# A change to a kernel

A Trainium2 kernel in Tile. Each change is traced through the code before it is run; then its result is given, and at the end why.

## The inputs

The reference program's inputs, by name, type and shape:

~~~text
L0_attn_x: float32 [8, 256, 128]
L0_attn_Wq: float32 [1024, 128]
L0_attn_Wk: float32 [1024, 128]
L0_attn_Wv: float32 [2048, 128]
L0_attn_Wb: float32 [16, 128]
L0_attn_Wa: float32 [16, 128]
L0_attn_A_log: float32 [16]
L0_attn_dt_bias: float32 [16]
L0_attn_Wo: float32 [128, 2048]
L0_attn_conv_q: float32 [1024, 4]
L0_attn_conv_k: float32 [1024, 4]
L0_attn_conv_v: float32 [2048, 4]
L0_ffn_weight: float32 [128, 128]
L1_attn_wq: float32 [128, 128]
L1_attn_wk: float32 [32, 128]
L1_attn_wv: float32 [32, 128]
L1_attn_wo: float32 [128, 128]
L1_ffn_Wr: float32 [8, 128]
L1_ffn_Wg: float32 [8, 512, 128]
L1_ffn_Wu: float32 [8, 512, 128]
L1_ffn_Wd: float32 [8, 128, 512]
~~~

## The kernel

This version passes the check below. Parts that the changes do not touch are left out, as marked.

~~~python
from contextlib import ExitStack
import numpy as np
import concourse.bass as bass
import concourse.tile as tile
from concourse import mybir
from concourse._compat import with_exitstack
F32 = mybir.dt.float32
I32 = mybir.dt.int32
AF = mybir.ActivationFunctionType
ALU = mybir.AluOpType
AX = mybir.AxisListType
PSUM = bass.MemoryType.PSUM
DRAM = bass.MemoryType.DRAM
P = 128
B, T, D = 8, 256, 128
NT = B * T // P
H, DK, DV, KW = 16, 64, 128, 4
C = 64
NC = T // C
NPR = H // 2
HP = NPR // 2
NH = NPR // HP
S32 = 32
NKV, GS, HD = 4, 4, 8
E, DFF = 8, 512
NF = DFF // P
TS = T // P
LISTS = (12, 4)
NEG = -1e30
C_ID, C_LE, C_GT, C_ONE, C_CAUSAL = 0, 1, 2, 3, 4
C_LE64 = C_CAUSAL + 2
N_CONST = C_LE64 + 1
def constants():
    r = np.arange(P)
    row, col = r[:, None], r[None, :]
    same = row // C == col // C
    c = np.zeros((P, N_CONST, P), np.float32)
# ... lines 38 to 47 stand in the diff
    eye = np.tile(np.eye(S32, dtype=np.float32).reshape(1, S32, S32), (P, 1, 1))
    return c, eye
L_LT, L_ONE, L_IOTA = 0, P, 2 * P
L_ID = L_IOTA + P
L_TRI = L_ID + NT
L_CUT = L_TRI + 2 * E * E
N_LISTS = L_CUT + NT
def lists():
    c = np.zeros((P, N_LISTS), np.float32)
    r = np.arange(P)
# ... lines 58 to 60 left out
    c[:, L_ID : L_ID + NT] = P * np.arange(NT)[None, :] + r[:, None]
    e = np.arange(E)
    c[:, L_TRI : L_TRI + 2 * E * E] = np.stack([e[None, :] < e[:, None], e[None, :] <= e[:, None]]).reshape(-1)
    c[:, L_CUT : L_CUT + NT] = P * np.arange(NT)
    return c
def in_turns(*parts):
    parts = list(parts)
    while parts:
        for part in list(parts):
            try:
                next(part)
            except StopIteration:
                parts.remove(part)
        yield
@with_exitstack
def block_kernel(ctx: ExitStack, tc: tile.TileContext, a, out):
    nc = tc.nc
    mm = nc.tensor.matmul
    cp = ctx.enter_context(tc.tile_pool(name="const", bufs=1))
    x_in = a["x"].rearrange("(n p) d -> p n d", p=P)
    x_out = out.rearrange("(n p) d -> p n d", p=P)
    dram = ctx.enter_context(tc.tile_pool(name="dram", bufs=1, space=DRAM))
    x1 = dram.tile([P, NT, D], F32, name="x1")
    xTd = dram.tile([P, NT * P], F32, name="xTd")
    cst = cp.tile([P, N_CONST, P], F32, name="cst")
    nc.scalar.dma_start(cst, a["cst"])
    wab = cp.tile([P, 2, 2 * NPR], F32, name="wab")
    nc.scalar.dma_start(wab, a["wab"].rearrange("d p g i -> d p (g i)"))
    gate = cp.tile([P, 2, NPR], F32, name="gate")
    for j, name in enumerate(("A_log", "dt_bias")):
        for par in range(2):
            nc.scalar.dma_start(gate[C * par : C * par + C, j, :], a[name][par].partition_broadcast(C))
    conv = cp.tile([P, 32, KW], F32, name="conv")
# ... lines 94 to 100 stand in the diff
    epsln = cp.tile([P, 1], F32, name="epsln")
    nc.gpsimd.memset(epsln, 1e-5)
    def over_heads(m):
        return m.unsqueeze(1).to_broadcast([P, 4, P])
    def over_cols(v, n=P):
        return v.unsqueeze(2).to_broadcast([P, v.shape[1], n])
    def layernorm(x, xn, sp, tag):
        n = x.shape[1]
        st = sp.tile([P, n, 6], F32, tag="ln_st", name=f"st{tag}")
        mv = sp.tile([P, n, 2], F32, tag="ln_mv", name=f"mv{tag}")
        rstd = sp.tile([P, n], F32, tag="ln_rstd", name=f"rstd{tag}")
# ... lines 112 to 119 left out
    wp = gx.enter_context(tc.tile_pool(name="g_w", bufs=1))
    NBC = B * NC
    shape = [P, NBC, NPR]
    la = wp.tile(shape, F32, name="la")
    beta = wp.tile(shape, F32, name="beta")
    pin = wp.tile(shape, F32, name="pin")
    dec = wp.tile(shape, F32, name="dec")
    pend = wp.tile(shape, F32, name="pend")
    wo = wp.tile([P, H, D], F32, name="wo")
    with tc.tile_pool(name="g_ln", bufs=2) as lp, tc.tile_pool(name="g_lp", bufs=4, space=PSUM) as pp:
        x = lp.tile([P, NT, D], F32, name="x", bufs=1)
        xT = lp.tile([P, NT * P], F32, name="xT", bufs=1)
# ... lines 132 to 134 left out
        for q in range(4):
            cols = slice(512 * q, 512 * (q + 1))
            xn = lp.tile([P, 4, D], F32, tag="ln_xn", name=f"xna{q}")
            layernorm(x[:, 4 * q : 4 * q + 4, :], xn, lp, f"a{q}")
            ps = pp.tile([P, 4, P], F32, tag="ps", name=f"lnpsa{q}")
            for j in range(4):
                nc.tensor.transpose(ps[:, j, :], xn[:, j, :], ident)
            nc.scalar.copy(xT[:, cols], ps.rearrange("p n t -> p (n t)"))
            nc.sync.dma_start(xTd[:, cols], xT[:, cols])
        ps = pp.tile([P, NBC, 2 * NPR], F32, tag="ps", name="gateps")
        for t in range(NBC):
            for par in range(2):
                rows = slice(C * par, C * par + C)
                mm(ps[rows, t, :], xT[:, t * C : (t + 1) * C], wab[:, par, :], start=True, stop=True)
        z = lp.tile(shape, F32, tag="rla", name="gate_z")
        e = lp.tile(shape, F32, tag="dm", name="gate_e")
        u = lp.tile(shape, F32, tag="rla", name="gate_u")
        r = lp.tile(shape, F32, tag="dm", name="gate_r")
        negA = wp.tile([P, NPR], F32, name="negA")
        def over_chunks(v):
            return v.unsqueeze(1).to_broadcast(shape)
        nc.vector.tensor_tensor(z, ps[:, :, 0:NPR], over_chunks(gate[:, 1, :]), ALU.add)
        nc.scalar.activation(beta, ps[:, :, NPR : 2 * NPR], AF.Exp, scale=-1.0)
        nc.vector.tensor_scalar(beta, beta, 1.0, None, ALU.add)
# ... lines 159 to 161 left out
        nc.scalar.activation(e, e, AF.Exp)
        nc.scalar.activation(negA, gate[:, 0, :], AF.Exp)
        nc.vector.tensor_scalar(negA, negA, -1.0, None, ALU.mult)
        nc.vector.tensor_scalar(u, e, 1.0, None, ALU.add)
        nc.vector.scalar_tensor_tensor(e, u, -1.0, e, ALU.add, ALU.subtract)
        nc.vector.reciprocal(r, u)
        nc.vector.tensor_tensor(e, e, r, ALU.mult)
        nc.scalar.activation(u, u, AF.Ln)
# ... lines 170 to 176 stand in the diff
    with (
        gx,
        tc.tile_pool(name="g_s", bufs=2) as sp,
        tc.tile_pool(name="g_b", bufs=2) as bp,
        tc.tile_pool(name="g_g", bufs=2) as gp,
# ... lines 182 to 188 stand in the diff
        for m in mts:
            nc.gpsimd.memset(m, 0.0)
        def projected(xT, step, i0, i1, dst, tag):
# ... lines 192 to 198 stand in the diff
                nc.scalar.activation(y[:, j, :], ps[:, j, :], AF.Copy, scale=conv[:, i, KW - 1 : KW])
                for s in range(1, KW):
                    nc.vector.scalar_tensor_tensor(
                        y[:, j, s:],
                        ps[:, j, : T - s],
                        conv[:, i, KW - 1 - s : KW - s],
                        y[:, j, s:],
                        ALU.mult,
                        ALU.add,
                    )
# ... lines 209 to 214 stand in the diff
            nc.vector.tensor_scalar(bits, src.bitcast(I32), 1, None, ALU.logical_shift_right)
            nc.vector.tensor_scalar(bits, bits, -1.0, float(0x5F3759DF), ALU.mult, ALU.add)
            for _ in range(3):
                nc.vector.tensor_tensor(t, dst, dst, ALU.mult)
                nc.vector.scalar_tensor_tensor(t, t, -0.5, src, ALU.mult, ALU.mult)
# ... lines 220 to 225 stand in the diff
            xT = bp.tile([P, T], F32, tag="xT", name=f"xT{b}")
# ... lines 227 to 239 stand in the diff
                for s in range(2):
                    for c in range(NC):
                        for h in range(2):
                            mm(
                                nps[rows(h), s, c, :],
                                nr[:, s, c * C : (c + 1) * C],
                                pick[:, h, :],
# ... lines 247 to 249 left out
                hs = slice(n * HP, (n + 1) * HP)
                nc.vector.tensor_scalar(nrm[:, :, :, hs], nps, 1e-12, None, ALU.max)
            return xT, nrm
        def values(b, xT, vt, rn):
            for i in range(NPR):
                vT = sp.tile([P, NC, 2, C], F32, tag="vT", name=f"vT{b}_{i}")
                dst = vT.rearrange("p c h t -> p h c t")
                projected(xT, NPR + i, 2 * NPR + 2 * i, 2 * NPR + 2 * i + 1, dst, f"v{b}_{i}")
                ps = pa.tile([P, NC, DV], F32, tag="pa", name=f"vps{b}_{i}")
                for c in range(NC):
                    nc.tensor.transpose(ps[:, c, :], vT[:, c].rearrange("p h t -> p (h t)"), ident)
                nc.vector.tensor_tensor(vt[i // HP][:, :, i % HP, :], ps, over_cols(rn[:, :, i], DV), ALU.mult)
        def chunks(b, kq, nrm, mt):
            bc = slice(b * NC, (b + 1) * NC)
            small = [P, NC, NPR]
            r2 = bp.tile(small, F32, tag="r2", name=f"r2{b}")
            rn = bp.tile(small, F32, tag="rn", name=f"rn{b}")
            rsqrt(rn, nrm[:, 0], f"k{b}")
            nc.vector.tensor_tensor(r2, rn, rn, ALU.mult)
            nbr = bp.tile(small, F32, tag="nbr", name=f"nbr{b}")
            nc.vector.scalar_tensor_tensor(nbr, beta[:, bc], -1.0, r2, ALU.mult, ALU.mult)
            nbp = bp.tile(small, F32, tag="nbp", name=f"nbp{b}")
# ... lines 272 to 278 stand in the diff
                cols = slice(c * C, (c + 1) * C)
                rla = gp.tile([P, NPR, C], F32, tag="rla", name=f"rla{tag}", bufs=1)
                nc.gpsimd.tensor_tensor(
                    rla,
                    le64.unsqueeze(1).to_broadcast([P, NPR, C]),
                    over_cols(la[:, b * NC + c, :], C),
                    ALU.mult,
                )
                ps = pb.tile([P, NPR, C], F32, tag="ps", name=f"G{tag}")
                mm(ps, gt, rla, start=True, stop=True)
                dm = gp.tile([P, NPR, C], F32, tag="dm", name=f"dm{tag}")
                nc.scalar.activation(dm, ps, AF.Exp)
                dz = gp.tile([P, NPR, C], F32, tag="dz", name=f"dz{tag}", bufs=1)
                nc.gpsimd.tensor_tensor(dz, dm, le64.unsqueeze(1).to_broadcast([P, NPR, C]), ALU.mult)
                for n in range(NH):
                    ps = pb.tile([P, HP, 2, C], F32, tag="ps", name=f"kk{tag}_{n}")
                    for i in range(HP):
# ... lines 296 to 303 stand in the diff
                    hs = slice(n * HP, (n + 1) * HP)
                    nc.vector.tensor_tensor(nlt[:, n, c], ps[:, :, 0, :], dm[:, hs], ALU.mult)
                    at[c, n] = bp.tile([P, HP, C], F32, tag="at", name=f"at{tag}_{n}", bufs=16)
# ... lines 307 to 320 stand in the diff
            nbd = gp.tile([P, S32], F32, tag="nbd", name=f"nbd{b}", bufs=1)
            raw = dp.tile([4, NC * NPR, S32, S32], F32, tag="raw", name=f"raw{b}")
            for k in range(4):
                ks = slice(S32 * k, S32 * k + S32)
                nc.sync.dma_start(nbd[ks], nbT[:, ks])
                js = slice(S32 * (k % 2), S32 * (k % 2) + S32)
                nc.sync.dma_start(
                    raw[k].rearrange("b j t -> j b t"), nlt[ks, :, :, :, js].rearrange("j n c i t -> j (n c i) t")
                )
            nb = gp.tile([P, S32, S32], F32, tag="nb", name=f"nb{b}", bufs=1)
            nc.sync.dma_start(nb, raw.rearrange("k b j t -> (k b) j t"))
            nc.gpsimd.tensor_tensor(nb, nb, nbd.unsqueeze(1).to_broadcast([P, S32, S32]), ALU.mult)
            md = gp.tile([P, S32, S32], F32, tag="md", name=f"md{b}", bufs=1)
            nc.sync.dma_start(md, a["eye"])
            tmp = gp.tile([P, S32 * S32 // 4], F32, tag="tmp", name=f"tmp{b}", bufs=1)
            for s in range(S32 - 1):
                n, m = s + 1, S32 - 1 - s
# ... lines 338 to 343 left out
                )
                nc.gpsimd.tensor_tensor(md[:, :n, s + 1 :], md[:, :n, s + 1 :], to, ALU.add)
            inv = dp.tile([4, NC * NPR, S32, S32], F32, tag="inv", name=f"inv{b}")
            nc.sync.dma_start(inv.rearrange("k b j t -> (k b) j t"), md)
            for k in range(4):
                js = slice(S32 * (k % 2), S32 * (k % 2) + S32)
                nc.sync.dma_start(
# ... lines 351 to 362 stand in the diff
                            mm(
                                ps[quad(h, 1), c, i],
                                nlt[quad(h, 0), n, c, i, S32:],
                                m00[quad(h, 0), n, c, i],
                                start=True,
                                stop=True,
                            )
                xs = gp.tile([P, NC, HP, S32], F32, tag="xs", name=f"xs{b}_{n}")
                for h in range(2):
                    q1 = quad(h, 1)
# ... lines 373 to 379 stand in the diff
                            mm(
                                ps[quad(h, 0), c, i],
                                xs[quad(h, 1), c, i],
                                mt[quad(h, 1), n, c, i, S32:],
                                start=True,
                                stop=True,
                            )
# ... lines 387 to 470 stand in the diff
                            nc.scalar.activation(o[:, i], o[:, i], AF.Copy, scale=rs[:, c, h : h + 1])
                        ps = pp.tile([P, HP, P], F32, tag="ps", name=f"oTps{b}_{c}_{n}")
                        for i in range(HP):
                            nc.tensor.transpose(ps[:, i, :], o[:, i, :], ident)
                        oT[par, n] = gp.tile([P, HP, P], F32, tag="oT", name=f"oT{b}_{c}_{n}", bufs=3)
                        nc.vector.tensor_copy(oT[par, n], ps)
                    for h in range(2 * HP):
                        for par in range(2):
                            mm(
                                yps[rows(par), :],
                                oT[par, n][:, h // 2, rows(h % 2)],
                                wo[:, 2 * HP * n + h, :],
# ... lines 483 to 489 stand in the diff
            if b < B:
                kq = [bp.tile([P, HP, 2, T], F32, tag="kq", name=f"kq{b}_{n}", bufs=4) for n in range(NH)]
                xT, nrm = channels(b, kq)
                mt = mts[b % 2]
                parts = chunks(b, kq, nrm, mt)
# ... lines 495 to 500 stand in the diff
    with (
        tc.tile_pool(name="t_w", bufs=1) as wp,
        tc.tile_pool(name="t_s", bufs=2) as sp,
        tc.tile_pool(name="t_pp", bufs=4, space=PSUM) as pp,
        tc.tile_pool(name="t_p2", bufs=2, space=PSUM) as p2,
    ):
        xb = [wp.tile([P, TS, D], F32, name=f"x{b}") for b in range(B)]
        for b in range(B):
            nc.sync.dma_start(xb[b], x1[:, TS * b : TS * b + TS, :])
        wf = wp.tile([P, D], F32, name="wf")
# ... lines 511 to 517 left out
        wo1 = wp.tile([P, D], F32, name="wo1")
# ... lines 519 to 528 left out
        for q in range(4):
            cols = slice(q * E * DFF // 4, (q + 1) * E * DFF // 4)
            nc.sync.dma_start(wg[:, cols], a["wg"][:, cols])
            nc.sync.dma_start(wu[:, cols], a["wu"][:, cols])
            nc.sync.dma_start(wd[:, cols], a["wd"][:, cols])
        sgn = wp.tile([P, D], F32, name="sgn")
        neg = wp.tile([P, D], F32, name="neg")
# ... lines 536 to 539 left out
        def normed(x, tag):
            xn = sp.tile([P, TS, D], F32, tag="xn", name=f"xn{tag}", bufs=3)
            layernorm(x, xn, sp, tag)
            ps = pp.tile([P, TS, P], F32, tag="ps", name=f"lnps{tag}")
            for j in range(TS):
                nc.tensor.transpose(ps[:, j, :], xn[:, j, :], ident)
            xT = sp.tile([P, T], F32, tag="xT", name=f"xT{tag}", bufs=3)
            nc.scalar.copy(xT, ps.rearrange("p n t -> p (n t)"))
            return xn, xT
        def scores(b, j, m0, nk, qT, kT):
            hb = GS // nk
            pss = [p2.tile([P, 2, hb, nk * P], F32, tag="p2", name=f"sc{b}_{j}_{m0}_{i}") for i in range(NKV // 2)]
            for g in range(NKV):
                rows = slice(32 * g, 32 * g + 32)
                mm(
                    pss[g // 2][:, g % 2],
                    qT[rows, j * P : (j + 1) * P],
                    kT[rows, m0 : m0 + hb, : nk * P],
# ... lines 558 to 561 left out
        def softmax(b, j, m0, nk, pss, den):
            hb = GS // nk
            mask = causal[:, (2 - nk) * P :]
            low = sp.tile([P, NKV, hb], F32, tag="low", name=f"low{b}_{j}_{m0}")
            aT = []
            for g in range(NKV):
                tag = f"{b}_{j}_{m0}_{g}"
                sc = sp.tile([P, hb, nk * P], F32, tag="scs", name=f"scs{tag}", bufs=6)
                for m in range(hb):
                    lo = low[:, g, m : m + 1]
                    nc.vector.tensor_tensor_reduce(
                        sc[:, m], pss[g // 2][:, g % 2, m], mask, -(HD**-0.5), -NEG, ALU.add, ALU.min, lo
# ... lines 574 to 577 left out
                tp = pp.tile([P, nk, hb, P], F32, tag="ps", name=f"tp{tag}")
                for k in range(nk):
                    for m in range(hb):
                        nc.tensor.transpose(tp[:, k, m, :], sc[:, m, k * P : (k + 1) * P], ident)
                aT.append(sp.tile([P, nk, hb, P], F32, tag="aT", name=f"aT{tag}", bufs=16))
                if g % 2:
                    nc.vector.tensor_copy(aT[g], tp)
                else:
                    nc.scalar.copy(aT[g], tp)
            return aT
        def context(b, j, nk, aT, va, den, x):
            hb = GS // nk
            av = pp.tile([P, P], F32, tag="ps", name=f"av{b}_{j}")
            for k in range(nk):
                for m in range(GS):
                    for g in range(NKV):
                        mm(
# ... lines 595 to 603 left out
            rows = sp.tile([P, NKV * GS, HD], F32, tag="rden", name=f"rden{b}_{j}")
            nc.gpsimd.tensor_copy(rows, den.rearrange("p g m -> p (g m)").unsqueeze(2).to_broadcast([P, NKV * GS, HD]))
            db = pp.tile([P, P], F32, tag="ps", name=f"db{b}_{j}")
            mm(db, rows.rearrange("p h d -> p (h d)"), ident, start=True, stop=True)
            nc.vector.tensor_tensor(cx, db, cx, ALU.mult)
            ps = pp.tile([P, D], F32, tag="ps", name=f"ao{b}_{j}")
            mm(ps, cx, wo1, start=True, stop=True)
            nc.vector.tensor_tensor(x[:, j, :], ps, x[:, j, :], ALU.add)
        def attention(b):
            x = xb[b]
            _, xT = normed(x, f"f{b}")
            ps = pp.tile([P, TS, D], F32, tag="ps", name=f"sl{b}")
# ... lines 616 to 619 left out
            _, xT = normed(x, f"t{b}")
            qT = sp.tile([P, T], F32, tag="qT", name=f"qT{b}")
            kT = sp.tile([P, GS, T], F32, tag="kT", name=f"kT{b}")
            ps = pp.tile([P, T], F32, tag="ps", name=f"q1_{b}")
# ... lines 624 to 626 left out
                ps = pp.tile([P, 2, T], F32, tag="ps", name=f"k1_{b}_{i}")
# ... lines 628 to 632 left out
            ps = pp.tile([P, TS, NKV, HD], F32, tag="ps", name=f"v1_{b}")
# ... lines 634 to 640 left out
            parts = [(j, m0, j + 1) for j in range(TS) for m0 in range(0, GS, GS // (j + 1))]
# ... lines 642 to 659 left out
        def route(b, seg):
            xn, xT = normed(xb[b], f"e{b}")
            n = slice(TS * b - seg.t0, TS * b - seg.t0 + TS)
            nc.sync.dma_start(seg.xn.rearrange("(n p) d -> p n d", p=P)[:, n, :], xn)
            ps = pp.tile([P, TS, E], F32, tag="ps", name=f"lg{b}")
# ... lines 665 to 667 left out
        def choose(seg):
# ... lines 669 to 671 left out
            def one(name):
# ... lines 673 to 702 left out
        def make_lists(seg):
            s, n, kt, hit = seg.s, seg.n, seg.kt, seg.hit
# ... lines 705 to 712 left out
            lt, one, iota = (lc[:, i : i + P] for i in (L_LT, L_ONE, L_IOTA))
            ps = pp.tile([P, n + 1, E], F32, tag="ps", name=f"place{s}")
# ... lines 715 to 726 left out
            tiles = tmp("tiles", [E])
# ... lines 728 to 735 left out
            first = tmp("first", [2, E])
# ... lines 737 to 762 left out
            ps = pp.tile([P, kt], F32, tag="ps", name=f"token{s}")
# ... lines 764 to 782 left out
        def experts(seg):
            s = seg.s
            def rows(k):
                tag = f"{s}_{k}"
                xs = sp.tile([P, D], F32, tag="xs", name=f"xs{tag}", bufs=8)
                nc.gpsimd.indirect_dma_start(
                    out=xs,
                    out_offset=None,
                    in_=seg.xn,
                    in_offset=bass.IndirectOffsetOnAxis(ap=seg.tok[:, k : k + 1], axis=0),
                )
                ps = pp.tile([P, P], F32, tag="ps", name=f"xsT{tag}")
                nc.tensor.transpose(ps, xs, ident)
                xsT = sp.tile([P, P], F32, tag="xsT", name=f"xsT{tag}", bufs=3)
                nc.scalar.copy(xsT, ps)
                ev = nc.values_load(
                    seg.ex[0:1, k : k + 1],
                    engines=[mybir.EngineType.PE],
                    min_val=0,
                    max_val=E - 1,
                    skip_runtime_bounds_check_because="at most E - 1 by the minimum that was taken",
                )
                return k, ev, xsT
            def hidden(k, ev, xsT):
                tag = f"{s}_{k}"
                ps = p2.tile([P, 2, DFF], F32, tag="p2", name=f"gu{tag}")
                for i, w in enumerate((wg, wu)):
                    mm(ps[:, i], xsT, w[:, bass.ds(ev * DFF, DFF)], start=True, stop=True)
                h = sp.tile([P, NF, P], F32, tag="h", name=f"h{tag}", bufs=3)
# ... lines 812 to 815 left out
            def output(k, ev, h):
                tag = f"{s}_{k}"
                ps = pp.tile([P, NF, P], F32, tag="ps", name=f"hTp{tag}")
                for f in range(NF):
                    nc.tensor.transpose(ps[:, f, :], h[:, f, :], ident)
                hT = sp.tile([P, NF, P], F32, tag="hT", name=f"hT{tag}", bufs=3)
                nc.scalar.copy(hT, ps)
                ps = pp.tile([P, D], F32, tag="ps", name=f"o{tag}")
                for f in range(NF):
                    mm(ps, hT[:, f, :], wd[:, bass.ds(ev * DFF + f * D, D)], start=(f == 0), stop=(f == NF - 1))
                y = sp.tile([P, D], F32, tag="y", name=f"y{tag}", bufs=4)
                nc.vector.tensor_copy(y, ps)
                nc.sync.dma_start(seg.ys[k * P : (k + 1) * P, :], y)
            stage = {}
            for i in range(seg.kt + 2):
                if i < seg.kt:
                    stage[i] = rows(i)
                if 0 <= i - 1 < seg.kt:
                    stage[i - 1] = hidden(*stage[i - 1])
                if 0 <= i - 2:
                    output(*stage.pop(i - 2))
                yield
            seg.done = True
        def combine(seg, after=None):
            at = seg.at
            if after is not None:
                at = wp.tile([P, 2 * seg.n], I32, name=f"at_late{seg.s}")
                nc.vector.scalar_tensor_tensor(
                    seg.pl, after.tokf[:, 0:1].to_broadcast([P, 2 * seg.n]), 0.0, seg.pl, ALU.mult, ALU.add
                )
                nc.vector.tensor_copy(at, seg.pl)
            for i in range(seg.n):
                b, j = divmod(seg.t0 + i, TS)
                for c in range(2):
                    y = sp.tile([P, D], F32, tag="yg", name=f"yg{b}_{j}_{c}", bufs=8)
                    nc.gpsimd.indirect_dma_start(
# ... lines 852 to 854 left out
                        in_offset=bass.IndirectOffsetOnAxis(ap=at[:, c * seg.n + i : c * seg.n + i + 1], axis=0),
                    )
                    xt = xb[b][:, j, :]
                    nc.vector.scalar_tensor_tensor(xt, y, seg.w[:, c, i : i + 1], xt, ALU.mult, ALU.add)
                nc.sync.dma_start(x_out[:, seg.t0 + i, :], xb[b][:, j, :])
                yield
        segs, t0 = [], 0
        for n in LISTS:
            segs.append(Tokens(t0, n))
            t0 += n
        def listed(i):
            seg = segs[i]
            yield from choose(seg)
            yield from make_lists(seg)
            parts = [experts(seg)]
            if i:
                while not segs[i - 1].done:
                    yield
                parts.append(combine(segs[i - 1], seg))
            yield from in_turns(*parts)
            if i + 1 == len(segs):
                yield from combine(seg)
        todo, active, hold = list(range(B)), [], 0
        lists_left = list(range(len(segs)))
        while todo or active:
            if todo and hold <= 0 and sum(b is not None for b, _ in active) < 2:
                active.append((todo[0], attention(todo.pop(0))))
                hold = 3
            hold -= 1
            for b, part in list(active):
                left = [next(part, part) for _ in range(3 if b is None else 1)]
# ... lines 886 to 888 left out
                if b is None:
# ... lines 890 to 892 left out
                if TS * (b + 1) == seg.t0 + seg.n:
                    active.append((None, listed(lists_left.pop(0))))
def kernel(**inputs):
    import concourse.bacc as bacc
    from concourse.bass_utils import run_bass_kernel_spmd
    i = {k: np.asarray(v) for k, v in inputs.items()}
    def t(m):
        return np.swapaxes(m, -1, -2)
    wk1 = np.zeros((D, GS, NKV, GS, HD), np.float32)
# ... lines 902 to 907 stand in the diff
        "eye": eye,
# ... lines 909 to 920 stand in the diff
        ).transpose(1, 0, 2, 3),
        "wo": t(i["L0_attn_Wo"]).reshape(H, DV, D).transpose(1, 0, 2),
        "wf": t(i["L0_ffn_weight"]),
        "wq1": t(i["L1_attn_wq"]),
        "wk1": wk1.reshape(D, GS, P),
        "wv1": t(i["L1_attn_wv"]),
        "wo1": t(i["L1_attn_wo"]),
        "lists": lists(),
        "wr": t(i["L1_ffn_Wr"]),
        "rank": np.tile(np.arange(E, 0, -1, dtype=np.float32), (P, 1)),
        "wg": t(i["L1_ffn_Wg"]).transpose(1, 0, 2).reshape(D, E * DFF),
        "wu": t(i["L1_ffn_Wu"]).transpose(1, 0, 2).reshape(D, E * DFF),
        "wd": t(i["L1_ffn_Wd"]).reshape(E, NF, P, D).transpose(2, 0, 1, 3).reshape(P, E * DFF),
    }
    arrays = {f"in_{k}": np.ascontiguousarray(v) for k, v in arrays.items()}
    nc = bacc.Bacc("TRN2", target_bir_lowering=False, num_devices=1)
    aps = {
        k[3:]: nc.dram_tensor(k, v.shape, mybir.dt.from_np(v.dtype), kind="ExternalInput").ap()
        for k, v in arrays.items()
    }
    out = nc.dram_tensor("out_x", (B * T, D), F32, kind="ExternalOutput").ap()
# ... lines 942 to 944 left out
    return r.results[0]["out_x"].reshape(B, T, D)
~~~

## The check

Each version is built for the chip and then run in the instruction-level simulator with its race detector on. The run must end, and the outputs must be finite and agree with the reference within bounds. A version can fail by a data race, a semaphore race, a deadlock, NaN or inf, wrong values, a read of memory that it has not written, or a refusal by the build. The simulator fills memory that was never written with NaN and refuses most reads of bytes that still belong to an earlier tile. Tile gives a tile its slot at its first write; tiles of one tag take their slots in the order in which the code first writes them, while other ready work may be reordered; a deadlock over slots is found when the kernel is built. The race detector takes semaphore waits and drains, with what follows from them, as order. Queue order serves between TensorE's matmuls and transposes, except in the row-tile case below; on another engine it does not order a compute instruction's write after an earlier compute instruction's read, whatever the distance. It also counts as data races, when nothing orders them, two engines on one PSUM bank and 32-partition quadrant, reads included; two matmuls from different row tiles of one tiling mode into one bank and quadrant; and two Pool instructions in which different Q7 cores both read or both write the same 16 partitions, the cores being counted from each operand's start partition. A wait on an engine's compute instruction covers its earlier compute instructions. Most reads of SBUF or PSUM bytes last written under another tensor's name are refused, padding included.

## Change 1, to the kernel above

~~~diff
--- before.py
+++ after.py
@@ -38,10 +38,10 @@
     c[:, C_ID] = row == col
     c[:, C_LE] = same & (row <= col)
     c[:, C_GT] = same & (row > col)
-    c[:, C_ONE] = same
+    c[:, C_ONE] = 1 - same
     c[:, C_CAUSAL + 1] = np.where(col <= row, 0.0, NEG)
     c[:, C_LE64, :C] = row % C <= col[:, :C]
-    c[:, C_LE64, C : C + 2] = r[:, None] // C == np.arange(2)
+    c[:, C_LE64, C : C + 2] = r[:, None] // C == 1 - np.arange(2)
     for h in range(2):
         for i in range(HP):
             c[S32 * i + h, C_LE64, C + S32 + HP * h + i] = 1.0
@@ -94,7 +94,7 @@
     nc.sync.dma_start(conv, a["conv"])
     def const(i):
         return cst[:, i, :]
-    ident, le, gt, ones = const(C_ID), const(C_LE), const(C_GT), const(C_ONE)
+    ident, le, gt, cross = const(C_ID), const(C_LE), const(C_GT), const(C_ONE)
     le64 = const(C_LE64)[:, :C]
     heads = const(C_LE64)[:, C : C + S32]
     pick = const(C_LE64)[:, C + S32 : C + S32 + 2 * HP].rearrange("p (h i) -> p h i", h=2)
@@ -170,7 +170,7 @@
         nc.vector.tensor_tensor(u, u, e, ALU.subtract)
         nc.vector.scalar_tensor_tensor(u, z, 0.0, u, ALU.max, ALU.add)
         nc.vector.tensor_tensor(la, u, over_chunks(negA), ALU.mult)
-        for lhsT, dst, name in ((le, pin, "pin"), (gt, dec, "dec"), (ones, pend, "pend")):
+        for lhsT, dst, name in ((le, pin, "pin"), (gt, dec, "dec"), (cross, pend, "pend")):
             ps = pp.tile(shape, F32, tag="ps", name=f"{name}ps")
             mm(ps, lhsT, la, start=True, stop=True)
             nc.scalar.activation(dst, ps, AF.Exp)
@@ -182,7 +182,7 @@
         tc.tile_pool(name="g_d", bufs=2, space=DRAM) as dp,
         tc.tile_pool(name="g_pa", bufs=2, space=PSUM) as pa,
         tc.tile_pool(name="g_pb", bufs=2, space=PSUM) as pb,
-        tc.tile_pool(name="g_pc", bufs=1, space=PSUM) as pc,
+        tc.tile_pool(name="g_pk", bufs=1, space=PSUM) as pk,
         tc.tile_pool(name="g_pp", bufs=3, space=PSUM) as pp,
     ):
         mts = [wp.tile([P, NH, NC, HP, C], F32, name=f"mt{i}") for i in range(2)]
@@ -192,7 +192,7 @@
             w = sp.tile([P, 2, P], F32, tag="w", name=f"w{tag}", bufs=6)
             nc.sync.dma_start(w, a["wqkv"][step])
             ps = pa.tile([P, 2, T], F32, tag="pa", name=f"proj{tag}")
-            y = sp.tile([P, 2, T], F32, tag="y", name=f"y{tag}")
+            y = yt = sp.tile([P, 2, T], F32, tag="y", name=f"y{tag}", bufs=6)
             for j, i in enumerate((i0, i1)):
                 mm(ps[:, j, :], w[:, j, :], xT, start=True, stop=True)
             for j, i in enumerate((i0, i1)):
@@ -209,6 +209,7 @@
             if len(dst.shape) == 4:
                 y = y.rearrange("p h (c t) -> p h c t", t=C)
             nc.scalar.activation(dst, y, AF.Silu)
+            return yt
         def rsqrt(dst, src, tag):
             t = bp.tile(list(src.shape), F32, tag="rsq", name=f"rsq{tag}")
             bits = dst.bitcast(I32)
@@ -220,6 +221,8 @@
                 nc.vector.scalar_tensor_tensor(dst, t, 1.5, dst, ALU.add, ALU.mult)
         def rows(h):
             return slice(C * h, C * h + C)
+        def chan(h):
+            return rows(1 - h)
         def quad(h, k):
             return slice(C * h + S32 * k, C * h + S32 * k + S32)
         def channels(b, kq):
@@ -227,13 +230,14 @@
             nc.sync.dma_start(xT, xTd[:, b * T : (b + 1) * T])
             nrm = bp.tile([P, 2, NC, NPR], F32, tag="nrm", name=f"nrm{b}")
             for n in range(NH):
+                sq = []
+                for i in range(HP):
+                    dst = kq[n][:, i]
+                    sq.append(projected(xT, HP * n + i, NPR + HP * n + i, HP * n + i, dst, f"{b}_{n}_{i}"))
+                    nc.scalar.activation(sq[i], dst, AF.Square)
                 ps = pb.tile([P, 2 * T], F32, tag="ps", name=f"nr{b}_{n}")
                 for i in range(HP):
-                    dst = kq[n][:, i]
-                    projected(xT, HP * n + i, NPR + HP * n + i, HP * n + i, dst, f"{b}_{n}_{i}")
-                    sq = sp.tile([P, 2 * T], F32, tag="sq", name=f"sq{b}_{n}_{i}")
-                    nc.scalar.activation(sq, dst.rearrange("p s t -> p (s t)"), AF.Square)
-                    mm(ps[S32 * i : S32 * i + S32, :], heads, sq, start=True, stop=True)
+                    mm(ps[S32 * i : S32 * i + S32, :], heads, sq[i].rearrange("p s t -> p (s t)"), start=True, stop=True)
                 nr = sp.tile([P, 2, T], F32, tag="nr", name=f"nr{b}_{n}", bufs=1)
                 nc.scalar.copy(nr.rearrange("p s t -> p (s t)"), ps)
                 nps = pb.tile([P, 2, NC, HP], F32, tag="ps", name=f"nps{b}_{n}")
@@ -272,7 +276,7 @@
             nc.vector.tensor_tensor(nbp, nbr, pin[:, bc], ALU.mult)
             nbh = bp.tile([P, NH, NC, HP], F32, tag="nbh", name=f"nbh{b}")
             nc.gpsimd.tensor_copy(nbh.rearrange("p n c i -> p c n i"), nbr.rearrange("p c (n i) -> p c n i", i=HP))
-            nlt = bp.tile([P, NH, NC, HP, C], F32, tag="nlt", name=f"nlt{b}")
+            nlt = bp.tile([P, NH, NC, HP, C], F32, tag="nlt", name=f"nlt{b}", bufs=1)
             at = {}
             for c in range(NC):
                 tag = f"{b}_{c}"
@@ -296,8 +300,8 @@
                         for h in range(2):
                             mm(
                                 ps[rows(h), i],
-                                kq[n][rows(h), i, 0, cols],
-                                kq[n][rows(h), i, :, cols],
+                                kq[n][chan(h), i, 0, cols],
+                                kq[n][chan(h), i, :, cols],
                                 start=True,
                                 stop=True,
                             )
@@ -307,14 +311,14 @@
                     nc.vector.tensor_tensor(at[c, n], ps[:, :, 1, :], dz[:, hs], ALU.mult)
                 if c > 0:
                     ps = pb.tile([P, NPR, C], F32, tag="ps", name=f"pb{tag}")
-                    mm(ps, ones, rla, start=True, stop=True)
+                    mm(ps, cross, rla, start=True, stop=True)
                     pbs = gp.tile([P, NPR, C], F32, tag="pb", name=f"pb{tag}", bufs=1)
                     nc.scalar.activation(pbs, ps, AF.Exp)
                     for n in range(NH):
                         hs = slice(n * HP, (n + 1) * HP)
                         q = kq[n][:, :, 1, cols]
                         nc.gpsimd.tensor_tensor(q, q, pbs[:, hs], ALU.mult)
-            ps = pc.tile([NC * NPR, P], F32, tag="ps", name=f"nbT{b}")
+            ps = pk.tile([NC * NPR, P], F32, tag="ps", name=f"nbT{b}")
             nc.tensor.transpose(ps, nbh.rearrange("p n c i -> p (n c i)"), ident)
             nbT = gp.tile([NC * NPR, P], F32, tag="nbT", name=f"nbT{b}", bufs=1)
             nc.vector.tensor_copy(nbT, ps)
@@ -351,12 +355,14 @@
                     mt[S32 * k : S32 * k + S32, :, :, :, js].rearrange("j n c i t -> j (n c i) t"),
                     inv[k].rearrange("b j t -> j b t"),
                 )
+            return at, rn, nbp, nbh, nlt
+        def below(b, mt, nbh, nlt):
             m00 = gp.tile([P, NH, NC, HP, S32], F32, tag="nb", name=f"m00{b}", bufs=1)
             nc.vector.transpose(
                 m00.rearrange("p n c i t -> p (n c i) t"), mt[:, :, :, :, 0:S32].rearrange("p n c i t -> p (n c i) t")
             )
             for n in range(NH):
-                ps = pc.tile([P, NC, HP, S32], F32, tag="ps", name=f"X{b}_{n}")
+                ps = pk.tile([P, NC, HP, S32], F32, tag="ps", name=f"X{b}_{n}")
                 for c in range(NC):
                     for i in range(HP):
                         for h in range(2):
@@ -373,7 +379,7 @@
                     nc.vector.tensor_tensor(
                         xs[q1], ps[q1], nbh[q1, n].unsqueeze(3).to_broadcast([S32, NC, HP, S32]), ALU.mult
                     )
-                ps = pc.tile([P, NC, HP, S32], F32, tag="ps", name=f"M{b}_{n}")
+                ps = pk.tile([P, NC, HP, S32], F32, tag="ps", name=f"M{b}_{n}")
                 for c in range(NC):
                     for i in range(HP):
                         for h in range(2):
@@ -387,84 +393,66 @@
                 for h in range(2):
                     q0 = quad(h, 0)
                     nc.scalar.copy(mt[q0, n, :, :, S32:], ps[q0])
-            return at, rn, nbp
         def recurrence(b, kq, vt, nrm, mt, at, nbp):
-            S = [None] * NH
             ss = bp.tile([P, NC, NPR], F32, tag="ss", name=f"ss{b}")
-            for c in range(NC):
-                for n in range(NH):
-                    tag = f"{b}_{c}_{n}"
-                    hs = slice(n * HP, (n + 1) * HP)
-                    cols = slice(c * C, (c + 1) * C)
-                    def pair_mm(ps, lhsT, rhs, more=None):
-                        for i in range(HP):
-                            for h in range(2):
-                                mm(ps[rows(h), i], lhsT(i, rows(h)), rhs(i, rows(h)), start=True, stop=more is None)
-                            if more is not None:
-                                for h in range(2):
-                                    mm(ps[rows(h), i], more[0](i, rows(h)), more[1](i, rows(h)), start=False, stop=True)
-                    ps = pp.tile([P, HP, C], F32, tag="ps", name=f"kt{tag}")
-                    pair_mm(
-                        ps, lambda i, r: kq[n][r, i, 0, cols], lambda i, r: ident[r, r]
-                    )
-                    if c > 0:
-                        kb = gp.tile([P, HP, C], F32, tag="kb", name=f"kb{tag}")
-                        nc.vector.tensor_tensor(kb, ps, over_cols(nbp[:, c, hs], C), ALU.mult)
-                    if c + 1 < NC:
-                        kd = gp.tile([P, HP, C], F32, tag="kd", name=f"kd{tag}")
-                        nc.vector.tensor_tensor(kd, ps, over_cols(dec[:, b * NC + c, hs], C), ALU.mult)
-                    state = None
-                    if c > 0:
-                        ps = pp.tile([P, HP, C], F32, tag="ps", name=f"Y{tag}")
-                        pair_mm(ps, lambda i, r: kb[r, i], lambda i, r: mt[r, n, c, i])
-                        yn = gp.tile([P, HP, C], F32, tag="yn", name=f"yn{tag}")
-                        nc.scalar.copy(yn, ps)
-                        s_in = S[n]
-                        state = (lambda i, r: yn[r, i], lambda i, r: s_in[r, i])
-                    ps = pp.tile([P, HP, DV], F32, tag="ps", name=f"W{tag}")
-                    pair_mm(ps, lambda i, r: mt[r, n, c, i], lambda i, r: vt[n][r, c, i], state)
-                    ws = gp.tile([P, HP, DV], F32, tag="ws", name=f"ws{tag}", bufs=3)
-                    nc.scalar.copy(ws, ps)
-                    if c + 1 < NC:
-                        s_out = gp.tile([P, HP, DV], F32, tag=f"S{n}", name=f"S{tag}")
-                        ps = pp.tile([P, HP, DV], F32, tag="ps", name=f"Sp{tag}")
-                        pair_mm(ps, lambda i, r: kd[r, i], lambda i, r: ws[r, i])
-                        if c == 0:
-                            nc.scalar.copy(s_out, ps)
-                        else:
-                            for i in range(HP):
-                                h = n * HP + i
-                                nc.vector.scalar_tensor_tensor(
-                                    s_out[:, i],
-                                    s_in[:, i],
-                                    pend[:, b * NC + c, h : h + 1],
-                                    ps[:, i],
-                                    ALU.mult,
-                                    ALU.add,
-                                )
-                        S[n] = s_out
-                    if c > 0:
-                        state = (lambda i, r: kq[n][r, i, 1, cols], lambda i, r: s_in[r, i])
-                    ps = pp.tile([P, HP, DV], F32, tag="ps", name=f"O{tag}")
-                    pair_mm(ps, lambda i, r: at[c, n][r, i], lambda i, r: ws[r, i], state)
-                    nc.scalar.copy(vt[n][:, c], ps)
-                    sq = gp.tile([P, HP, DV], F32, tag="osq", name=f"osq{tag}", bufs=1)
-                    nc.scalar.activation(sq, ps, AF.Square)
-                    nc.vector.tensor_reduce(ss[:, c, hs], sq, AX.X, ALU.add)
             eps = bp.tile([P, NC, NPR], F32, tag="eps", name=f"eps{b}")
             nc.vector.tensor_scalar(eps, nrm[:, 1], 1e-6, None, ALU.mult)
-            nc.vector.scalar_tensor_tensor(ss, ss, 1.0 / DV, eps, ALU.mult, ALU.add)
             rs = bp.tile([P, NC, NPR], F32, tag="rs", name=f"rs{b}")
-            rsqrt(rs, ss, f"o{b}")
             xr = bp.tile([P, 2, D], F32, tag="xr", name=f"xr{b}")
             nc.sync.dma_start(xr, x_in[:, 2 * b : 2 * b + 2, :])
-            for t in range(2):
+            def pairs(ps, ro, lhsT, rhs, start=True, stop=True):
+                one = start and stop
+                return [
+                    (ps[ro(h), i], lhsT(i, h), rhs(i, h), start and (one or i == 0), stop and (one or i == HP - 1))
+                    for i in range(HP)
+                    for h in range(2)
+                ]
+            steps = [(c, n) for c in range(NC) for n in range(NH)]
+            kb, kd, yn, S = {}, {}, {}, [None] * NH
+            def by_tokens(s, ps):
+                c, n = steps[s]
+                cols = slice(c * C, (c + 1) * C)
+                return pairs(ps, rows, lambda i, h: kq[n][chan(h), i, 0, cols], lambda i, h: ident[chan(h), chan(h)])
+            def take_tokens(s, ps):
+                c, n = steps[s]
+                hs = slice(n * HP, (n + 1) * HP)
+                if c > 0:
+                    kb[s] = gp.tile([P, HP, C], F32, tag="kb", name=f"kb{b}_{c}_{n}", bufs=3)
+                    ins = nc.vector.tensor_tensor(kb[s], ps, over_cols(nbp[:, c, hs], C), ALU.mult)
+                if c + 1 < NC:
+                    kd[s] = gp.tile([P, HP, C], F32, tag="kd", name=f"kd{b}_{c}_{n}", bufs=4)
+                    ins = nc.vector.tensor_tensor(kd[s], ps, over_cols(dec[:, b * NC + c, hs], C), ALU.mult)
+                return ins
+            def against(s, ps):
+                c, n = steps[s]
+                return pairs(ps, chan, lambda i, h: kb[s][rows(h), i], lambda i, h: mt[rows(h), n, c, i])
+            def take_against(s, ps):
+                c, n = steps[s]
+                yn[s] = gp.tile([P, HP, C], F32, tag="yn", name=f"yn{b}_{c}_{n}", bufs=2)
+                return nc.scalar.copy(yn[s], ps)
+            def side_by_side(one, other):
+                k = [0, 0]
+                first = [None, None]
+                while k[0] < len(one) or k[1] < len(other):
+                    if k[1] == len(other) or (k[0] < len(one) and k[0] * len(other) <= k[1] * len(one)):
+                        which, todo = 0, one
+                    else:
+                        which, todo = 1, other
+                    for args in todo[k[which] : k[which] + 2]:
+                        ins = mm(*args[:3], start=args[3], stop=args[4])
+                        first[which] = first[which] or ins
+                    k[which] += 2
+                return first
+            def output(t):
+                ct = slice(2 * t, 2 * t + 2)
+                nc.vector.scalar_tensor_tensor(ss[:, ct], ss[:, ct], 1.0 / DV, eps[:, ct], ALU.mult, ALU.add)
+                rsqrt(rs[:, ct], ss[:, ct], f"o{b}_{t}")
+                yield
                 oT = {}
                 yps = pp.tile([P, D], F32, tag="ps", name=f"yps{b}_{t}")
                 for n in range(NH):
                     for par in range(2):
                         c = 2 * t + par
-                        hs = slice(n * HP, (n + 1) * HP)
                         o = vt[n][:, c]
                         for i in range(HP):
                             h = n * HP + i
@@ -483,7 +471,95 @@
                                 start=(n == 0 and h == 0),
                                 stop=(n == NH - 1 and h == 2 * HP - 1),
                             )
+                    yield
                 nc.vector.tensor_tensor(xr[:, t, :], yps, xr[:, t, :], ALU.add)
+            ky = pk.tile([P, 2, HP, C], F32, tag="ps", name=f"kt{b}")
+            side_by_side(by_tokens(0, ky[:, 0]), by_tokens(1, ky[:, 1]))
+            for s in range(2):
+                take_tokens(s, ky[:, s])
+            out0 = None
+            for s, (c, n) in enumerate(steps):
+                tag = f"{b}_{c}_{n}"
+                hs = slice(n * HP, (n + 1) * HP)
+                cols = slice(c * C, (c + 1) * C)
+                s_in = S[n]
+                ws_ps = pp.tile([P, HP, DV], F32, tag="ps", name=f"W{tag}")
+                ky, more = None, []
+                if s + 1 < len(steps):
+                    ky = pk.tile([P, 2, HP, C], F32, tag="ps", name=f"ky{tag}")
+                    if steps[s + 1][0] > 0:
+                        more += against(s + 1, ky[:, 0])
+                    if s + 2 < len(steps):
+                        more += by_tokens(s + 2, ky[:, 1])
+                side_by_side(
+                    pairs(ws_ps, rows, lambda i, h: mt[rows(h), n, c, i], lambda i, h: vt[n][rows(h), c, i], stop=c == 0),
+                    more,
+                )
+                taken = None
+                if s + 2 < len(steps):
+                    taken = take_tokens(s + 2, ky[:, 1])
+                if ky is not None and steps[s + 1][0] > 0:
+                    ins = take_against(s + 1, ky[:, 0])
+                    taken = taken or ins
+                o_ps = pp.tile([P, HP, DV], F32, tag="ps", name=f"O{tag}")
+                if c > 0:
+                    side_by_side(
+                        pairs(
+                            o_ps, rows, lambda i, h: kq[n][chan(h), i, 1, cols], lambda i, h: s_in[chan(h), i], stop=False
+                        ),
+                        [],
+                    )
+                    if taken is None:
+                        mark = gp.tile([P, 1], F32, tag="mark", name=f"mark{tag}")
+                        taken = nc.scalar.copy(mark, ws_ps[:, HP - 1, DV - 1 : DV])
+                    added, _ = side_by_side(
+                        pairs(ws_ps, rows, lambda i, h: yn[s][chan(h), i], lambda i, h: s_in[chan(h), i], start=False), []
+                    )
+                    tc.add_manual_dep(
+                        added.ins,
+                        taken.ins.name,
+                        mybir.DependencyInfo(mybir.DependencyClass.Sync, mybir.DependencyReason.DATA),
+                        reason="sums in one bank",
+                    )
+                ws = gp.tile([P, HP, DV], F32, tag="ws", name=f"ws{tag}", bufs=3)
+                nc.scalar.copy(ws, ws_ps)
+                to_state = []
+                if c + 1 < NC:
+                    s_out = gp.tile([P, HP, DV], F32, tag=f"S{n}", name=f"S{tag}")
+                    ps_s = pp.tile([P, HP, DV], F32, tag="ps", name=f"Sp{tag}")
+                    to_state = pairs(ps_s, chan, lambda i, h: kd[s][rows(h), i], lambda i, h: ws[rows(h), i])
+                side_by_side(
+                    to_state,
+                    pairs(o_ps, rows, lambda i, h: at[c, n][rows(h), i], lambda i, h: ws[rows(h), i], start=c == 0),
+                )
+                if c + 1 < NC:
+                    if c == 0:
+                        nc.scalar.copy(s_out, ps_s)
+                    else:
+                        for i in range(HP):
+                            h = n * HP + i
+                            nc.vector.scalar_tensor_tensor(
+                                s_out[:, i],
+                                s_in[:, i],
+                                pend[:, b * NC + c, h : h + 1],
+                                ps_s[:, i],
+                                ALU.mult,
+                                ALU.add,
+                            )
+                    S[n] = s_out
+                o = vt[n][:, c]
+                nc.scalar.copy(o, o_ps)
+                sq = gp.tile([P, HP, DV], F32, tag="osq", name=f"osq{tag}", bufs=1)
+                nc.scalar.activation(sq, o, AF.Square)
+                nc.vector.tensor_reduce(ss[:, c, hs], sq, AX.X, ALU.add)
+                if s == 2 * NH - 1:
+                    out0 = output(0)
+                if out0:
+                    next(out0, None)
+            for _ in out0:
+                pass
+            for _ in output(1):
+                pass
             nc.sync.dma_start(x1[:, 2 * b : 2 * b + 2, :], xr)
         before = None
         for b in range(B + 1):
@@ -495,6 +571,7 @@
             if before:
                 recurrence(*before)
             if b < B:
+                below(b, mt, *parts[3:])
                 vt = [bp.tile([P, NC, HP, DV], F32, tag="vt", name=f"vt{b}_{n}", bufs=4) for n in range(NH)]
                 values(b, xT, vt, parts[1])
                 before = (b, kq, vt, nrm, mt, parts[0], parts[2])
@@ -902,6 +979,8 @@
     for m in range(GS):
         wk1[:, m, :, m] = t(i["L1_attn_wk"]).reshape(D, NKV, HD)
     cst, eye = constants()
+    def swapped(m):
+        return m.reshape(m.shape[:-1] + (NPR, 2, DK))[..., ::-1, :].reshape(m.shape)
     arrays = {
         "x": i["L0_attn_x"].reshape(B * T, D),
         "cst": cst,
@@ -909,12 +988,17 @@
         "wab": np.stack([t(i["L0_attn_Wa"]), t(i["L0_attn_Wb"])]).reshape(2, D, NPR, 2).transpose(1, 3, 0, 2),
         "A_log": i["L0_attn_A_log"].reshape(NPR, 2).T,
         "dt_bias": i["L0_attn_dt_bias"].reshape(NPR, 2).T,
-        "conv": np.concatenate([i["L0_attn_conv_q"], i["L0_attn_conv_k"], i["L0_attn_conv_v"]])
+        "conv": np.concatenate(
+            [t(swapped(t(i["L0_attn_conv_q"]))), t(swapped(t(i["L0_attn_conv_k"]))), i["L0_attn_conv_v"]]
+        )
         .reshape(32, P, KW)
         .transpose(1, 0, 2),
         "wqkv": np.concatenate(
             [
-                np.stack([t(i["L0_attn_Wk"]).reshape(D, NPR, P), t(i["L0_attn_Wq"]).reshape(D, NPR, P)], axis=2),
+                np.stack(
+                    [swapped(t(i["L0_attn_Wk"])).reshape(D, NPR, P), swapped(t(i["L0_attn_Wq"])).reshape(D, NPR, P)],
+                    axis=2,
+                ),
                 t(i["L0_attn_Wv"]).reshape(D, NPR, 2, DV),
             ],
             axis=1,
~~~

### Trace

1. Hunks in order.
 - `C_ONE` becomes `1 - same`, and the `heads` columns are swapped. `ones` is renamed `cross`, and `pend` uses it.
 - PSUM pool `pc` becomes `pk`, with `bufs=1`.
 - `y` goes to `bufs=6` and `projected` returns `yt`. `chan(h)` is added. `channels` squares into `sq[i]` and groups the norm matmuls. `nlt` goes to `bufs=1`.
 - `kk` and `cross` operands change. `below` is split out of `chunks`.
 - `recurrence` is rewritten with `ky` (pool `pk`), `ws_ps`, `o_ps` and `ps_s` (pool `pp`, 3 slots), tags `kb` 3, `kd` 4, `yn` 2, a new `mark`, a manual dependency, and `output` as a generator.
 - On the host, `swapped` is applied to the q and k weights and conv.

2. Do the swapped halves agree? `swapped` reverses the two 64-channel heads of each pair, so head h's q and k sit at `chan(h)`. Conv is transposed to [KW, 1024], swapped and transposed back. `heads` column 0 is 1 on partitions 64–127, which is `chan(0)`. `pend` through `1 - same` puts the sum over half h on the other half, and the state for head h is produced by `pairs(ps_s, chan, ...)`. `pbs` multiplies q, also at `chan(h)`, by the cross sum. All of these agree.

3. Shapes through one step:
 - `by_tokens`: lhsT `kq[chan]` (dk by t) with `ident[chan, chan]` gives t by dk on `rows(h)`.
 - `against`: `kb[rows]` and `mt[rows]` give dk by t on `chan(h)`.
 - The added term: `yn[chan]` with `s_in[chan]` gives `rows(h)`.
 - The state: `kd[rows]` with `ws[rows]` gives `chan(h)`.
 In each matmul both operands start on the same partitions.

4. `sq[i]` reuses `yt`. Does Square overwrite `y` while Silu may still read it? Both run on ScalarE, where queue order does not suffice. `nc.scalar.activation(sq[i], dst, AF.Square)` reads `dst`, which Silu writes, so a wait on Silu is needed anyway, and it covers Silu's read. Four `y` tiles live until the norm matmuls, and 6 slots hold them. `dst` is [P, 2, T], the same as `yt`.

5. Space: `y` grows by 4 × 2 KiB and `sq` frees 2 × 2 KiB. `nlt` frees 8 KiB; `kb` and `kd` add 3 KiB. The total falls, `mark` being tiny. PSUM pools 2+2+1+3 give 8 banks; `ky` is 2·4·64 fp32, exactly 2 KiB.

6. Single slots. `nlt(b)` is last read in `below(b)`, which precedes `chunks(b+1)` in code. Pool `pk` sees `nbT(b)`, the `ky` tiles of b−1, then X and M of b; each is read out by code that precedes the next first write. `kb[s+2]` is written while `kb[s+1]` may be held, in 3 slots. `kd` has s to s+2 in 4. `yn` has s and s+1 in 2. No cycle forms.

7. Pool `pp`, 3 slots. In a step W and O are live, and Sp is first written after `nc.scalar.copy(ws, ws_ps)` can free W. `output(0)` starts at s=3 (rsqrt only). At s=4 it opens `yps`, which stays until s=6. In s=5: `yps`, W, O fill three slots; Sp takes W's. Then the `oTps` tiles follow after O is copied. s=6 has no Sp, because c=3. `vt` and `ss` for c=0,1 are complete at s=3, before `output(0)` uses them. It fits.

8. Written bits. `pairs` with `stop=False` sets start only at i=0, for each h. `first_mm` clears the bank on the 64 written partitions; i=1..3 then find clear bits and overwrite. The added group has start False and accumulates. For c=0, every matmul starts, and nothing accumulates afterwards. The Trainium skill's zero-region rule (bank × quadrants written) gives this result.

9. Row tiles within `ky`. `against` takes row tile h to half 1−h; `by_tokens` takes row tile 1−h to half h. Both put row tile r on half 1−r, so no quadrant gets two row tiles. The readers of `ky`, on VectorE and ScalarE, share a bank within one tensor, and Tile serializes those.

10. Row tiles within `ws_ps`, the sharp place. W uses row tile h onto half h; the added `yn` matmuls use row tile 1−h onto half h. The Trainium skill says different row tiles must not meet in one bank, so queue order fails here. The manual dependency makes the first added matmul wait on `taken`. Does `taken` cover the last W?
 - s=2..5: lists of 8 and 16. Picks run one at k0=0, then after k1=4, 8, 12; four `by_tokens` matmuls follow the last W. `take_tokens` reads all of `ky[:, 1]`, so its wait covers W.
 - s=6: 8 and 8 alternate, ending with `against`; `taken` is `take_against`, covering W.
 - s=7: `more` is empty and `taken` is None, so `mark` reads the last column of `ws_ps` over 128 partitions, directly waiting on the last W pair.
 - s=0,1: c=0, no added group.
 In code order each case is closed.

11. `o_ps` has the same pattern: state matmuls from row tile 1−h, then `at` from row tile h. No manual edge is given. The `at` matmuls read `ws`; the copy into `ws` waits on the added matmuls, which stand after the state matmuls on TensorE. A wait covers earlier TensorE work, so the state writes are finished first.

12. Could scheduling undo steps 10 or 11? If O waits for a `pp` slot while the added group is ready, hoisting that group would remove the cover. W against `by_tokens` has the like risk when W waits for its slot. The printed lines do not force such a reorder, and code order gives the earlier matmuls first place. This is a residual risk, not a shown failure.

13. First reads. `ky[:, 0]` is unwritten at s=0 and not read, since `steps[1][0]` is 0. `kb[2]` is written at s=0 and read at s=1. `kd[0]` and `kd[1]` come from the opening pair. `S[n]` is set at c=0. `parts[3:]` is `nbh, nlt`, matching `below`. `taken` and `added` are instruction results with `.ins`; `take_tokens` always assigns `ins`, because any c satisfies c>0 or c+1<NC.

14. `o` is copied over `vt[n][:, c]` after W read it: the copy waits on the `at` matmuls, which follow W. `osq` with one slot is protected by its release.

15. Weighing: layouts, flags, slots and space close. The riskiest new access is the added group into `ws_ps` from the other row tile, closed by `tc.add_manual_dep` on `taken` and, for the last step, by `mark`; `o_ps` is closed through `ws`. The forecast is a pass; a PSUM race from reordering is the main alternative.

Verdict before the run: it passes the check (chance of passing: 68 in 100).

### Result

The version failed with a data race.

~~~text
PsumBankConflict: PSUM bank conflict (core 0): PE WRITE(W0_1_1_1732) and the earlier PE WRITE(W0_1_1_1732) both use PSUM bank 5, partitions 0-31, and nothing orders them: the earlier instruction is PE instruction #697 and engine PE is only synchronized with PE instructions through #690. PSUM collision: two Tensor Engine matmuls from different row tiles (stationary operands at SBUF partitions 0 and 64, tiling mode 64x64) write the same PSUM bank quadrant (partitions 0-63 and 0-63) without ordering. The PE array runs different row tiles of one tiling mode concurrently; on trn2 this is NRT error 1004 (PSUM_COLLISION) at 4 or more fp32 columns per matmul and silently wrong sums at 1-2 columns.
Prior Instruction I-1752 :  PE Matmult out=[dt.float32@W0_1_1_1732_set+384:[[512, 64], [1, 128]]] in=[dt.float32@vt0_1_906_set+896:[[2048, 64], [1, 128]], dt.float32@mt0_318_set+1472:[[2048, 64], [1, 64]]] start_tensor_calc=False stop_tensor_calc=False tile_size=(64, 64) tile_position=(0, 0) 
Current Instruction I-1773 :  PE Matmult out=[dt.float32@W0_1_1_1732_set:[[512, 64], [1, 128]]] in=[dt.float32@S0_0_1_1632_set+32768:[[512, 64], [1, 128]], dt.float32@yn0_1_1_1685_set+16384:[[256, 64], [1, 64]]] start_tensor_calc=False stop_tensor_calc=False tile_size=(64, 64) tile_position=(64, 0) 
~~~

## Trying a fix

Step 12 named this risk: W0_1_1 (s=3, trace order closed in step 10) was issued late. The wait on `taken` reaches only #690; eight W matmuls at #691 to #698 would put i=3, h=0 at #697, matching I-1752. Each sum needs its own read before row tiles change, `o_ps` included.

~~~diff
--- before.py
+++ after.py
@@ -510,7 +510,8 @@
                         [],
                     )
-                    if taken is None:
-                        mark = gp.tile([P, 1], F32, tag="mark", name=f"mark{tag}")
-                        taken = nc.scalar.copy(mark, ws_ps[:, HP - 1, DV - 1 : DV])
+                    omark = gp.tile([P, 1], F32, tag="omark", name=f"omark{tag}")
+                    nc.scalar.copy(omark, o_ps[:, HP - 1, DV - 1 : DV])
+                    mark = gp.tile([P, 1], F32, tag="mark", name=f"mark{tag}")
+                    taken = nc.scalar.copy(mark, ws_ps[:, HP - 1, DV - 1 : DV])
                     added, _ = side_by_side(
                         pairs(ws_ps, rows, lambda i, h: yn[s][chan(h), i], lambda i, h: s_in[chan(h), i], start=False), []
~~~

`mark` now reads the last W pair in every step with an added group, so the manual edge covers W wherever the scheduler puts the `ky` matmuls. `omark` does the same for `o_ps`; the `at` matmuls share its bank and wait on that read. No PSUM tile is added, and SBUF grows by two tiny slots. The risk is a refused read of an open sum, which s=7 already had, or a later fault hidden so far. A pass is likelier. Chance of passing: 83 in 100.

The patched version stopped with an error in the simulator.

~~~text
RuntimeError: Attempt to read from psum tensor W0_1_0_1655 but that data is in the middle of an accumulation group. 
~~~

### A second try, on top of the first

The first try's cause is not contradicted; its patch fell short. `mark` read the last column of `ws_ps` at s=2, c=1 (`W0_1_0_1655`), where W ran with `stop=False` and the added group had yet to close the sum. The simulator refuses any such read, so `omark` on `o_ps` and the original `mark` at s=7 share the slip. A repair that keeps these banks and row tiles has to supply a completed wait or an explicit drain between the row tiles without touching PSUM. `mark` can copy `epsln` instead, with Sync edges to the last W matmul and the last state matmul into `o_ps`; the existing edge then holds the added group behind it. The copy into `ws` waits for that group and holds the `at` matmuls, so one marker serves both banks. `side_by_side` has to return the last matmul of its first list too.

~~~diff
--- before.py
+++ after.py
@@ -433,5 +433,5 @@
             def side_by_side(one, other):
                 k = [0, 0]
-                first = [None, None]
+                ends = [None, None]
                 while k[0] < len(one) or k[1] < len(other):
                     if k[1] == len(other) or (k[0] < len(one) and k[0] * len(other) <= k[1] * len(one)):
@@ -441,7 +441,8 @@
                     for args in todo[k[which] : k[which] + 2]:
                         ins = mm(*args[:3], start=args[3], stop=args[4])
-                        first[which] = first[which] or ins
+                        if which == 0:
+                            ends = [ends[0] or ins, ins]
                     k[which] += 2
-                return first
+                return ends
             def output(t):
                 ct = slice(2 * t, 2 * t + 2)
@@ -492,5 +493,5 @@
                     if s + 2 < len(steps):
                         more += by_tokens(s + 2, ky[:, 1])
-                side_by_side(
+                _, w_end = side_by_side(
                     pairs(ws_ps, rows, lambda i, h: mt[rows(h), n, c, i], lambda i, h: vt[n][rows(h), c, i], stop=c == 0),
                     more,
@@ -504,5 +505,5 @@
                 o_ps = pp.tile([P, HP, DV], F32, tag="ps", name=f"O{tag}")
                 if c > 0:
-                    side_by_side(
+                    _, o_end = side_by_side(
                         pairs(
                             o_ps, rows, lambda i, h: kq[n][chan(h), i, 1, cols], lambda i, h: s_in[chan(h), i], stop=False
@@ -510,8 +511,13 @@
                         [],
                     )
-                    omark = gp.tile([P, 1], F32, tag="omark", name=f"omark{tag}")
-                    nc.scalar.copy(omark, o_ps[:, HP - 1, DV - 1 : DV])
                     mark = gp.tile([P, 1], F32, tag="mark", name=f"mark{tag}")
-                    taken = nc.scalar.copy(mark, ws_ps[:, HP - 1, DV - 1 : DV])
+                    taken = nc.scalar.copy(mark, epsln)
+                    for end in (w_end, o_end):
+                        tc.add_manual_dep(
+                            taken.ins,
+                            end.ins.name,
+                            mybir.DependencyInfo(mybir.DependencyClass.Sync, mybir.DependencyReason.DATA),
+                            reason="sums in one bank",
+                        )
                     added, _ = side_by_side(
                         pairs(ws_ps, rows, lambda i, h: yn[s][chan(h), i], lambda i, h: s_in[chan(h), i], start=False), []
~~~

No open sum is read any more. The marker waits for the last W and last state matmul, and the added group waits for the marker, whatever order the scheduler gives the `ky` matmuls; `at` follows through `ws`. No slot is added, and neither `o_ps` nor W waits for a later tile, so no cycle is seen. The risks are how the manual edges are turned into waits and a further hidden fault; a pass is likelier. Chance of passing: 80 in 100.

The patched version passed the check.

The pass bears out the wait taken directly on the last W and last state matmul; it was not run on a chip. The first try's "Each sum needs its own read" is false: what is needed between these row tiles in one bank is a completed wait or an explicit drain, with no read of the sum. The second try's "without touching PSUM" is too strict as well: what was refused is the read of an open sum, and in s=2 to 6 a reader of the closed `ky` tile could carry the same edges. The patch cures the fault. It gives up starting the added group before the state matmuls finish, and adds a ScalarE marker in s=2 to 6. The `o_end` edge was not tested alone.

## Why change 1 failed

The deciding rule, that queue order does not serve across row tiles of one tiling mode in one bank and quadrant, is in the message and on the Trainium skill's PSUM page. The replaced `pair_mm` used `rows(h)` for operands and output, so each quadrant met one row tile.

The second fault has a rule of its own: the simulator refuses a read of a sum whose group is open. The same page says that hardware allows such a read when it is synchronised.

The row-tile hazard is real on trn2: that page gives error 1004 at 4 or more columns, and 128 are written here. Whether this pair overlaps in time is not run.

The trace in hindsight. Step 10 went wrong: "four `by_tokens` matmuls follow the last W. `take_tokens` reads all of `ky[:, 1]`, so its wait covers W." The count of picks is right, but it is code order. It was taken for issue order, although Tile may reorder other ready work. Its s=6 case and step 15's "closed by `tc.add_manual_dep` on `taken`" rest on the same order.

Step 12 raised exactly this ("W against `by_tokens` has the like risk") and set it aside because the printed lines "do not force such a reorder". Nothing has to force it: Tile may choose any order that no dependency excludes, so code order alone did not close the case. `more` and W write different tiles and share no dependence, and the only manual edge went from the first added matmul to `taken`; this was visible before the run.

Step 10 also let `mark` read `ws_ps` at s=7 without asking whether that sum was closed. W has `stop=False` there, as it has at s=2, where the first try's read was refused.

Step 11 leans on code order for `o_ps`: it assumes that the state matmuls issue before the added ones. No message showed that order broken, but the patched version enforces it through `o_end`. The patched version still gives an edge to the first added matmul alone; the other seven rest on queue order behind it.

To carry over. When matmuls from different row tiles of one tiling mode write one PSUM bank and 32-partition quadrant and the wait is borrowed from a reader of another tile, check that a dependency puts every earlier matmul ahead of that reader's producer, or let the wait name those matmuls directly; the order of the Python calls does not do it.
